# A change to a kernel

A Trainium2 kernel in raw Bass. Each change is traced through the code before it is run; then its result is given, and at the end why.

## The inputs

The reference program's inputs, by name, type and shape:

~~~text
L0_attn_x: float32 [2, 4096, 512]
L0_attn_wq: float32 [512, 512]
L0_attn_wk: float32 [512, 512]
L0_attn_wv: float32 [512, 512]
L0_attn_wo: float32 [512, 512]
L0_attn_wg1: float32 [512, 128]
L0_attn_wg2: float32 [128, 512]
L0_attn_norm_w: float32 [512]
L0_ffn_W_r: float32 [512, 512]
L0_ffn_W_k: float32 [512, 512]
L0_ffn_W_v: float32 [512, 512]
L0_ffn_mu_r: float32 [512]
L0_ffn_mu_k: float32 [512]
L0_c: float32 [2, 512]
L0_wmod: float32 [512, 3072]
~~~

## The kernel

This version passes the check below. Parts that the changes do not touch are left out, as marked.

~~~python
import concourse.bass as bass
from concourse import mybir
from contextlib import ExitStack
F32 = mybir.dt.float32
F32R = mybir.dt.float32r
I32 = mybir.dt.int32
ALU = mybir.AluOpType
ACT = mybir.ActivationFunctionType
P = 128
B, T, E = 2, 4096, 512
H = 4
KT = E // P
TB = 256
NC = TB // P
NB = B * T // TB
# ... lines 16 to 23 stand in the diff
QSCALE = float(2 * P) ** -0.5
XS = 4
def adaln_kernel(nc, x, wq, wk, wv, wo, wg1, wg2, norm_w, W_r, W_k, W_v, mu_r, mu_k, c, wmod, out):
    xf = x.rearrange("b t e -> (b t) e")
    of = out.rearrange("b t e -> (b t) e")
    x2d = nc.dram_tensor("x2_scratch", (B * T, E), F32, kind="Internal").ap()
    def sb(ctx, name, shape, dt=F32):
        return ctx.enter_context(nc.sbuf_tensor(name, shape, dt))
    def sem(ctx, name):
        return ctx.enter_context(nc.semaphore(name))
    def wait(eng, s, value):
        if not isinstance(value, int) or value > 0:
            eng.wait_ge(s, value)
    with ExitStack() as top:
        bank = [top.enter_context(nc.psum_tensor(f"bank{n}", [P, 512], F32)) for n in range(6)]
        lvl2 = top.enter_context(nc.psum_tensor("lvl2", [P, 1024], F32))
        lbank = [lvl2[:, 0:512], lvl2[:, 512:1024]]
        ident = sb(top, "ident", [P, P])
        flags = sb(top, "flags", [P, NB + 1])
        mhalf = sb(top, "mhalf", [P, NC])
        scl = [sb(top, f"scl{n}", [P, NB, KT]) for n in range(2)]
        sft = [sb(top, f"sft{n}", [P, NB, KT]) for n in range(2)]
        gab = sb(top, "gab", [P, 2 * B, E])
        vec = sb(top, "vec", [P, (B + 3) * KT])
        ffn_raw = [sb(top, f"ffn_raw{n}", [P, KT, E]) for n in range(2)]
        w_in = sem(top, "w_in")
        x2_out = [sem(top, f"x2_out{n}") for n in range(2)]
        xs = sb(top, "xs", [P, XS, NC * E])
        xn = sb(top, "xn", [P, NC, E])
        ln1, ln2 = (ln_state(top, sb, sem, f"ln{n}", xs, xn) for n in (1, 2))
        attn = ExitStack()
# ... lines 55 to 61 stand in the diff
        ffn(nc, sb, sem, wait, locals())
def ln_state(ctx, sb, sem, name, xs, xn):
    return {
        "xs": xs, "xn": xn,
        "st": sb(ctx, f"{name}_st", [P, NC, 6]), "mv": sb(ctx, f"{name}_mv", [P, NC, 2]),
        "ve": sb(ctx, f"{name}_ve", [P, NC]), "rs": sb(ctx, f"{name}_rs", [P, NC]),
        "x_in": [sem(ctx, f"{name}_x_in{n}") for n in range(2)],
        "stat": sem(ctx, f"{name}_stat"), "var": sem(ctx, f"{name}_var"), "ve_ready": sem(ctx, f"{name}_ve_ready"),
        "rstd": sem(ctx, f"{name}_rstd"), "xn_ready": sem(ctx, f"{name}_xn_ready"),
# ... lines 71 to 75 left out
def chunk(ln, n, ch):
    return ln["xs"][:, slot(n), ch * E:(ch + 1) * E].rearrange("p a e -> p (a e)")
def ln_load(sp, ln, src, n, par):
    sp.dma_start(ln["xs"][:, slot(n), :].rearrange("p a (c e) -> p (a c) e", c=NC),
                 src[rows(n), :].rearrange("(c p) e -> p c e", p=P)).then_inc(ln["x_in"][par], 16)
def ln_stats(dve, ln, n, half, par):
    dve.wait_ge(ln["x_in"][par], 16 * (half + 1))
    for ch in range(NC):
        last = dve.bn_stats(ln["st"][:, ch, :], chunk(ln, n, ch))
    last.then_inc(ln["stat"], 1)
def ln_var(dve, ln, n):
    for ch in range(NC):
        last = dve.bn_aggr(ln["mv"][:, ch, :], ln["st"][:, ch, :])
# ... lines 89 to 91 left out
def ln_rstd(pool, ln, mhalf, n):
    pool.wait_ge(ln["ve_ready"], n + 1)
    pool.tensor_tensor(out=ln["rs"][:, :], in0=ln["ve"][:, :], in1=mhalf[:, :], op=ALU.pow).then_inc(ln["rstd"], 1)
def ln_apply(dve, ln, n):
    dve.wait_ge(ln["rstd"], n + 1)
    for ch in range(NC):
        last = dve.tensor_scalar(ln["xn"][:, ch, :], chunk(ln, n, ch), ln["mv"][:, ch, 0:1], ln["rs"][:, ch:ch + 1],
# ... lines 99 to 105 stand in the diff
    COLS = (1, 0, 4, 3)
    ORDER = (1, 0, 2, 5, 4, 3)
    with ExitStack() as ctx:
        mod_raw = [sb(ctx, f"mod_raw{n}", [P, KT, E]) for n in range(3)] + env["ffn_raw"]
        mod_raw.append(mod_raw[0])
        raw = {n: sb(ctx, f"raw_{n}", [P, KT, E]) for n in "qkvo"}
        raw["g1"] = sb(ctx, "raw_g1", [P, KT, P])
        raw["g2"] = sb(ctx, "raw_g2", [P, 1, E])
        vrows = sb(ctx, "vrows", [(B + 3) * KT, P])
        cT, nw = env["vec"][:, 0:B * KT], env["vec"][:, B * KT:(B + 1) * KT]
# ... lines 116 to 118 left out
        mean_sb = sb(ctx, "mean_sb", [P, 1, E])
# ... lines 120 to 124 left out
        maskf = sb(ctx, "maskf", [P, 5, 64])
        small_in, vec_turned, vec_sb = (sem(ctx, n) for n in ("small_in", "vec_turned", "vec_sb"))
        mod_in = [sem(ctx, f"mod_in{n}") for n in range(6)]
        raw_in = {n: sem(ctx, f"raw_in_{n}") for n in ("q", "k", "v", "o", "g1", "g2")}
        sig_ready, silu_ready, mod_ready, row_sb, cols_ready, gate_rows, gates_spread = (
            sem(ctx, n) for n in ("sig_ready", "silu_ready", "mod_ready", "row_sb", "cols_ready", "gate_rows", "gates_spread"))
        const_set, step_pool = sem(ctx, "const_set"), sem(ctx, "step_pool")
        mcopy, mag, hi_done, wo_scaled, mean_ready, mean_copied, wo_centred = (
            sem(ctx, n) for n in ("mcopy", "mag", "hi_done", "wo_scaled", "mean_ready", "mean_copied", "wo_centred"))
        order = ["q", "k", "o", "v", "g1", "g2"]
        def vector_load(eng, n, src):
            eng.dma_start(vrows[(B + n) * KT:(B + n + 1) * KT, :], src.rearrange("(k p) -> k p", p=P)).then_inc(small_in, 16)
        with nc.Block() as block:
# ... lines 138 to 188 left out
            def _(pool):
# ... lines 190 to 203 left out
                for n, m in enumerate(LEVELS[:5]):
                    nb = 64 // m
# ... lines 206 to 212 left out
            def _(dve):
# ... lines 214 to 222 left out
                def cols(n):
                    dve.wait_ge(cols_ready, n + 1)
                    half = mcol[:, 2 * n:2 * n + 2, :, :]
                    dve.tensor_copy(half.rearrange("p v k b -> p (v k b)"), lvl2[:, n * 2 * KT * B:(n + 1) * 2 * KT * B]).then_inc(mcopy, 1)
# ... lines 227 to 244 left out
                dve.tensor_tensor(out=raw["o"][:, :, :], in0=raw["o"][:, :, :],
                                  in1=mean_sb[:, :, :].to_broadcast([P, KT, E]), op=ALU.subtract).then_inc(wo_centred, 1)
                dve.wait_ge(row_sb, 4)
                for n, v in enumerate(GATES):
                    dve.scalar_tensor_tensor(out=gmag[:, n, :], in0=mrow[:, v, :], scalar=-1.0, in1=mrow[:, v, :],
                                             op0=ALU.mult, op1=ALU.max)
                    last = dve.tensor_scalar(gsgn[:, n, :], mrow[:, v, :], 0.0, 2.0, ALU.is_ge, ALU.mult)
# ... lines 252 to 254 left out
                dve.wait_ge(mag, 2)
                dve.scalar_tensor_tensor(out=gmag[:, :, :], in0=gsgn[:, :, :], scalar=-1.0, in1=gmag[:, :, :],
                                         op0=ALU.add, op1=ALU.mult).then_inc(gate_rows, 1)
                for n, name in enumerate(("v", "g1", "g2", "o"), 3):
# ... lines 259 to 265 stand in the diff
                pe.wait_ge(small_in, 64)
                n = (B + 3) * KT
                pe.transpose(bank[5][:, 0:n], vrows[:, :], ident[0:n, 0:n]).then_inc(vec_turned, 1)
                pe.wait_ge(silu_ready, 1)
                def mod_rows(n):
                    v = ORDER[n]
                    pe.wait_ge(mod_in[v], 16)
                    for k in range(KT):
                        last = pe.matmul(bank[n][0:B, :], csil[:, :, k], mod_raw[n][:, k, :], start=(k == 0), stop=(k == KT - 1))
                    last.then_inc(mod_ready, 1)
                def mod_cols(n):
                    pe.wait_ge(row_sb, 2 if n == 0 else 6)
                    wait(pe, mcopy, n)
# ... lines 279 to 283 left out
                def spread(n):
                    pe.wait_ge(row_sb, 4)
                    for b in range(B):
                        pe.matmul(bank[n * B + b][:, :], sel[:, b, :], gmag[:, n, :], start=True, stop=True).then_inc(gates_spread, 1)
# ... lines 288 to 291 left out
                for k in range(KT):
                    last = pe.matmul(lvl2[:, 512:1024], mean_m[:, :], raw["o"][:, k, :], start=(k == 0), stop=(k == KT - 1))
                last.then_inc(mean_ready, 1)
                for n in range(2, 5):
                    mod_rows(n)
                pe.wait_ge(gate_rows, 1)
                spread(0)
                mod_rows(5)
# ... lines 300 to 306 stand in the diff
    with ExitStack() as ctx:
        tick = sb(ctx, "tick", [P, 1])
# ... lines 309 to 324 stand in the diff
        y = sb(ctx, "y", [P, NC, E])
        sto = sb(ctx, "sto", [P, NC, 6])
        mvo = sb(ctx, "mvo", [P, NC, 2])
# ... lines 328 to 335 stand in the diff
        rstdo, h_lo, x2_sb = (sem(ctx, n) for n in ("rstdo", "h_lo", "x2_sb"))
        def run(eng, start, body):
            start()
            body(0, 0, True, True, False)
            body(0, 1, True, True, True)
            with eng.Fori(1, NB // 2 - 1) as half:
                body(half, 0, True, True, True)
# ... lines 343 to 353 stand in the diff
                def store(n, par):
                    wait(sp, x2_sb, 2 * (n + 1))
                    sp.dma_start(x2d[rows(n), :].rearrange("(c p) e -> p c e", p=P),
                                 xs[:, slot(n), :].rearrange("p a (c e) -> p (a c) e", c=NC)).then_inc(x_out[par], 16)
                def body(half, par, has_next, has_next2, has_prev):
                    n = 2 * half + par
                    if has_next2:
                        wait(sp, x_out[par], 16 * half)
                        sp.wait_ge(ln["stat"], n + 1)
                        ln_load(sp, ln, xf, n + 2, par)
                    if not has_next:
# ... lines 365 to 372 left out
            def _(pool):
                def carry(ticks):
                    wait(pool, ticked, ticks)
                    pool.tensor_tensor(out=tick[:, :], in0=mhalf[:, 0:1], in1=mhalf[:, 0:1], op=ALU.mult).then_inc(ticked, 1)
                def rstd_o(n):
                    pool.wait_ge(ve_o, n + 1)
                    pool.tensor_tensor(out=rso[:, :], in0=veo[:, :], in1=mhalf[:, :], op=ALU.pow).then_inc(rstdo, 1)
                def h_low(n):
                    wait(pool, h_hi, n + 1)
                    pool.tensor_tensor(out=hT[1][:, :, :], in0=hF[:, :, :], in1=hT[0][:, :, :].bitcast(F32),
                                       op=ALU.subtract).then_inc(h_lo, 1)
                def add(n, ch):
                    wait(pool, y_sb, 2 * n + ch + 1)
                    carry(2 * n + ch)
                    dst = xs[:, slot(n), ch * E:(ch + 1) * E].rearrange("p a e -> p (a e)")
                    pool.tensor_tensor(out=dst, in0=dst, in1=y[:, ch, :], op=ALU.add).then_inc(x2_sb, 1)
# ... lines 389 to 406 left out
                ln_rstd(pool, ln2, mhalf, 0)
# ... lines 408 to 410 left out
            def _(act):
                def h_affine(n):
                    wait(act, h_lo, n)
                    for k in range(KT):
                        if k % 2 == 0:
                            act.wait_ge(mm["t1"], 2 * n + k // 2 + 1)
                        src = bank[5 - 5 * (k // 2)][:, (k % 2) * TB:(k % 2 + 1) * TB]
                        act.activation(hF[:, k, :], src, ACT.Identity, scale=scl[0][:, bass.ds(n, 1), k],
# ... lines 419 to 425 stand in the diff
                    act.activation(K[par][:, 4 * pair:4 * pair + 4, :].rearrange("p g t -> p (g t)"), bank[4 + pair][:, :], ACT.Sigmoid)
                    act.activation(f[:, 4 * pair:4 * pair + 4, :].rearrange("p g t -> p (g t)"), bank[4 + pair][:, :],
                                   ACT.Sigmoid, scale=-1.0).then_inc(k_f, 1)
                def v_copy(n, par, ch):
                    act.wait_ge(mm["v"], 2 * n + ch + 1)
                    act.copy(V[par][:, ch, :], bank[ch][:, :]).then_inc(v_sb, 1)
                def g1_high(n):
                    act.wait_ge(mm["g1"], n + 1)
                    act.copy(g1[0][:, :], bank[2][:, 0:TB]).then_inc(g1_hi, 1)
                def gate(n, par, ch):
                    wait(act, sto_s, 2 * (n - 1))
                    act.wait_ge(mm["gate"], 2 * n + ch + 1)
                    act.activation(og[par][:, ch, :], bank[ch][:, :], ACT.Sigmoid).then_inc(gate_sb, 1)
                def start():
                    for n, src in enumerate((env["W_r"], env["W_k"])):
                        act.dma_start(ffn_raw[n][:, :, :], src.rearrange("(k p) n -> p k n", p=P)).then_inc(w_in, 16)
# ... lines 442 to 446 left out
                    for ch in range(NC):
                        v_copy(0, 0, ch)
# ... lines 449 to 452 left out
                def body(half, par, has_next, has_next2, has_prev):
                    n = 2 * half + par
                    if has_prev:
                        for ch in range(NC):
                            act.wait_ge(mm["t2"], 2 * (n - 1) + ch + 1)
                            act.copy(ogT[0][:, ch, :, :].rearrange("p k t -> p (k t)"), bank[ch][:, :]).then_inc(ogt_hi, 1)
                    if has_next:
                        for pair in range(2):
                            q_gate(n + 1, 1 - par, pair)
# ... lines 462 to 478 stand in the diff
                        act.wait_ge(mm["kt"], 2 * n + ch + 1)
                        act.copy(Kt[:, ch, :, :].rearrange("p h t -> p (h t)"), bank[4 + ch][:, :]).then_inc(kt_sb, 1)
                    if has_next:
# ... lines 482 to 486 left out
                for ch in range(NC):
                    act.wait_ge(mm["t2"], 2 * (NB - 1) + ch + 1)
                    act.copy(ogT[0][:, ch, :, :].rearrange("p k t -> p (k t)"), bank[ch][:, :]).then_inc(ogt_hi, 1)
            @block.vector
            def _(dve):
                def h_high(n):
                    dve.wait_ge(h_full, 4 * (n + 1))
# ... lines 494 to 514 stand in the diff
                                      op=ALU.subtract).then_inc(g1_lo, 1)
                def ogt_low(n, ch):
                    dve.wait_ge(ogt_hi, 2 * n + ch + 1)
                    dve.tensor_tensor(out=ogT[1][:, ch, :, :].rearrange("p k t -> p (k t)"), in0=bank[ch][:, :],
                                      in1=ogT[0][:, ch, :, :].rearrange("p k t -> p (k t)").bitcast(F32),
                                      op=ALU.subtract).then_inc(ogt_lo, 1)
                def wo_scale(n, ch, b):
                    dve.wait_ge(mm["wo"], 2 * n + ch + 1)
                    dve.wait_ge(rstdo, n + 1)
                    wait(dve, x2_sb, 2 * (n - 1) + ch + 1)
                    dve.scalar_tensor_tensor(out=y[:, ch, :], in0=bank[3 - 2 * ch][:, :], scalar=rso[:, ch:ch + 1],
                                             in1=gab[:, bass.ds(b, 1), :].rearrange("p a e -> p (a e)"),
                                             op0=ALU.mult, op1=ALU.mult).then_inc(y_sb, 1)
                def tots(par, m):
                    cnt = G * P // m
                    off = G * P - 2 * cnt
                    t = f[:, :, :].rearrange("p g t -> p (g t)") if m == 1 else Tot[:, off:off + cnt]
                    return t.rearrange("p (n two) -> p n two", two=2)
# ... lines 533 to 588 stand in the diff
                    last.then_inc(varo, 1)
                    dve.wait_ge(varo, n + 1)
# ... lines 591 to 597 stand in the diff
                    h_high(0)
                    dve.wait_ge(mm["t1"], 2)
                    ln_apply(dve, ln, 1)
# ... lines 601 to 618 stand in the diff
                        level_update(n, par, m, idx, has_next2)
                        if m == 1 and has_prev:
# ... lines 621 to 631 stand in the diff
                            ln_stats(dve, ln, n + 2, half + 1, par)
                        if has_next2 and m == 64:
                            ln_var(dve, ln, n + 2)
                    if has_next2:
                        dve.wait_ge(mm["t1"], 2 * (n + 2))
                        ln_apply(dve, ln, n + 2)
                    if has_next:
# ... lines 639 to 641 left out
                    def gated(ch):
                        dve.wait_ge(mm["o"], 2 * n + ch + 1)
                        dve.wait_ge(gate_sb, 2 * n + ch + 1)
                        dve.tensor_tensor(out=og[par][:, ch, :], in0=bank[2][:, :], in1=og[par][:, ch, :], op=ALU.mult).then_inc(og_sb, 1)
# ... lines 646 to 650 left out
                    dve.wait_ge(level, NU * (n + 1))
                    wait(dve, s_flag, n)
# ... lines 653 to 656 left out
                    last.then_inc(s_mid, 1)
                    dve.wait_ge(mm["ds"], 2 * n + 2)
                    dve.wait_ge(s_mid, n + 1)
# ... lines 660 to 662 left out
                    last.then_inc(s_new, 1)
                    dve.wait_ge(s_new, n + 1)
                    dve.tensor_scalar(S[0][:, :, :], S[0][:, :, :], flags[:, bass.ds(n + 1, 1)], None, ALU.mult).then_inc(s_flag, 1)
# ... lines 666 to 685 left out
            def _(pe):
# ... lines 687 to 691 left out
                def t1(n):
# ... lines 693 to 708 left out
                def g1_rows():
                    product(bank[2][:, 0:TB], lambda a, s: W["g1"][a][:, s, :], lambda b, s: hT[b][:, s, :], KT).then_inc(mm["g1"], 1)
# ... lines 711 to 722 left out
                def start():
# ... lines 724 to 727 left out
                    pe.wait_ge(h_full, 4)
# ... lines 729 to 735 left out
                    pe.wait_ge(v_sb, 2)
                    for ch in range(NC):
                        gate_rows(ch)
                    pe.wait_ge(k_f, 2)
                    pe.wait_ge(gate_sb, 1)
                    t1(1)
                def body(half, par, has_next, has_next2, has_prev):
                    n = 2 * half + par
                    q, k = Q[par], K[par]
# ... lines 745 to 779 stand in the diff
                        t2(n - 1, 1 - par, 0)
                        wait(pe, y_sb, 2 * (n - 1))
                        t2(n - 1, 1 - par, 1)
                    if has_next:
                        pe.wait_ge(h_lo, n + 2)
# ... lines 785 to 798 stand in the diff
                    level_product(4)
                    if has_next:
                        pe.wait_ge(h_full, 4 * (n + 2))
                        rows_of("k", 1, 4, "k")
                    level_product(5)
                    if has_next:
                        pe.wait_ge(gate_sb, 2 * (n + 1))
                        wait(pe, ogt_lo, 2 * n)
                        v_rows(0)
                    level_product(6)
                    if has_next:
                        v_rows(1)
                    level_product(7)
                    if has_next:
                        pe.wait_ge(q_sb, 2 * (n + 2))
                        g1_rows()
                    if has_prev and has_next:
                        wait(pe, s_mid, n)
                        wo_rows(n - 1, 0)
                    pe.wait_ge(level, NU * (n + 1))
                    if has_next:
                        pe.wait_ge(k_f, 2 * (n + 2))
                    for ch in range(NC):
                        for h in range(H):
                            last = pe.transpose(bank[4 + ch][:, h * P:(h + 1) * P], k[:, h * NC + ch, :], ident[:, :])
                        last.then_inc(mm["kt"], 1)
                    if has_next:
                        pe.wait_ge(g1_lo, n + 2)
                        for ch in range(NC):
                            pe.wait_ge(v_sb, 2 * (n + 1) + ch + 1)
                            gate_rows(ch)
# ... lines 830 to 840 stand in the diff
                        pe.wait_ge(g1_lo, n + 2)
                    output(0)
                    if has_prev:
                        pe.wait_ge(y_sb, 2 * (n - 1) + 1)
                    elif has_next:
                        pe.wait_ge(q_sb, 2 * (n + 2))
                    for ch in range(NC):
                        pe.wait_ge(kt_sb, 2 * n + ch + 1)
                        if ch == 1:
                            pe.wait_ge(kt_sb, 2 * n + 1)
                        for h in range(H):
                            last = pe.matmul(bank[3 + ch][:, h * P:(h + 1) * P], Kt[:, ch, h, :], V[par][:, ch, h * P:(h + 1) * P],
                                             start=True, stop=True)
                        last.then_inc(mm["ds"], 1)
                    if has_next2:
                        pe.wait_ge(kt_sb, 2 * (n + 1))
                        pe.wait_ge(gate_sb, 2 * (n + 1) + 1)
                        t1(n + 2)
                    if has_prev and has_next:
                        pe.wait_ge(gate_sb, 2 * (n + 2))
                        wo_rows(n - 1, 1)
                    pe.wait_ge(s_mid, n + 1)
# ... lines 863 to 868 left out
                for ch in range(NC):
                    pe.wait_ge(s_mid, NB)
# ... lines 871 to 873 left out
def ffn(nc, sb, sem, wait, env):
    ident, flags, mhalf = (env[n] for n in ("ident", "flags", "mhalf"))
# ... lines 876 to 880 left out
    with ExitStack() as ctx:
# ... lines 882 to 886 left out
        ln, x2_out, xs, xn = (env[n] for n in ("ln2", "x2_out", "xs", "xn"))
# ... lines 888 to 900 left out
        mm = {n: sem(ctx, f"fmm_{n}") for n in ("t", "k", "r", "v")}
# ... lines 902 to 914 left out
        with nc.Block() as block:
# ... lines 916 to 959 left out
            def _(act):
# ... lines 961 to 968 left out
                def high(n, name):
                    ready, used, part, full, done = ((xk_f, "k", xk, xk32, xk_hi) if name == "k" else
# ... lines 971 to 1012 left out
            def _(dve):
                def shift(n, name):
# ... lines 1015 to 1018 left out
                    dst, mu, s = (xk32, muk, xk_f) if name == "k" else (xr32, mur, xr_f)
# ... lines 1020 to 1027 left out
                def low(n, name):
                    part, full, hi_s, lo_s = (xk, xk32, xk_hi, xk_lo) if name == "k" else (xr, xr32, xr_hi, xr_lo)
# ... lines 1030 to 1052 left out
                def body(half, par, has_next, has_next2, has_prev):
                    n = 2 * half + par
                    for pair in range(2):
                        part = rl[:, 2 * pair:2 * pair + 2, :]
# ... lines 1057 to 1060 left out
                    for pair in range(2):
                        part = rl[:, 2 * pair:2 * pair + 2, :]
# ... lines 1063 to 1162 left out
~~~

## The check

Each version is built for the chip and then run in the instruction-level simulator with its race detector on. The run must end, and the outputs must be finite and agree with the reference within bounds. A version can fail by a data race, a semaphore race, a deadlock, NaN or inf, wrong values, a read of memory that it has not written, or a refusal by the build. The simulator fills memory that was never written with NaN and refuses most reads of bytes that still belong to an earlier tile.

## Change 1, to the kernel above

~~~diff
--- before.py
+++ after.py
@@ -16,8 +16,9 @@
 BPB = NB // B
 G = H * NC
 LEVELS = [1, 2, 4, 8, 16, 32, 64]
-NL = len(LEVELS) + 1
-NM = 8
+NL = len(LEVELS)
+NM = 6
+QB = P // 32
 NU = len(LEVELS)
 EPS = 1e-5
 FLOOR = 0.25
@@ -55,7 +56,8 @@
         W = {}
         for name, kt, n in (("q", KT, E), ("k", KT, E), ("v", KT, E), ("o", KT, E), ("g1", KT, P), ("g2", 1, E)):
             W[name] = [sb(attn, f"w{name}_{part}", [P, kt, n], F32R) for part in ("hi", "lo")]
-        masks = sb(attn, "masks", [P, 5, 64], I32)
+        masks = sb(attn, "masks", [P, 5, 16], I32)
+        ident32 = sb(attn, "ident32", [P, 32])
         setup(nc, sb, sem, wait, locals())
         attend(nc, sb, sem, wait, locals())
         attn.close()
@@ -99,7 +101,8 @@
                                  ALU.subtract, ALU.mult)
     last.then_inc(ln["xn_ready"], 1)
 def setup(nc, sb, sem, wait, env):
-    bank, lvl2, ident, flags, mhalf, masks = (env[n] for n in ("bank", "lvl2", "ident", "flags", "mhalf", "masks"))
+    bank, lvl2, ident, flags, mhalf, masks, ident32 = (
+        env[n] for n in ("bank", "lvl2", "ident", "flags", "mhalf", "masks", "ident32"))
     scl, sft, gab, W, ln = (env[n] for n in ("scl", "sft", "gab", "W", "ln1"))
     wmod, c = env["wmod"], env["c"]
     GATES = (2, 5)
@@ -259,7 +262,10 @@
                     low(name, n)
                 cols(1)
                 dve.wait_ge(step_pool, 5 + 2 * 5)
-                dve.tensor_copy(masks[:, :, :], maskf[:, :, :])
+                for b in range(QB):
+                    quad = slice(32 * b, 32 * b + 32)
+                    dve.tensor_copy(masks[quad, :, :], maskf[quad, :, 16 * b:16 * b + 16])
+                    dve.tensor_copy(ident32[quad, :], ident[quad, quad])
             @block.tensor
             def _(pe):
                 pe.wait_ge(const_set, 3)
@@ -300,7 +306,8 @@
                 spread(1)
                 mod_cols(1)
 def attend(nc, sb, sem, wait, env):
-    bank, lvl2, lbank, ident, flags, mhalf, masks = (env[n] for n in ("bank", "lvl2", "lbank", "ident", "flags", "mhalf", "masks"))
+    bank, lbank, ident, flags, mhalf, masks, ident32 = (
+        env[n] for n in ("bank", "lbank", "ident", "flags", "mhalf", "masks", "ident32"))
     W, gab, scl, sft, xf, x2d = (env[n] for n in ("W", "gab", "scl", "sft", "xf", "x2d"))
     ffn_raw, w_in, ln = env["ffn_raw"], env["w_in"], env["ln1"]
     ln2, x_out, xs, xn = (env[n] for n in ("ln2", "x2_out", "xs", "xn"))
@@ -309,16 +316,17 @@
         ticked = sem(ctx, "ticked")
         hF = sb(ctx, "hF", [P, KT, TB])
         hT = [sb(ctx, f"hT_{part}", [P, KT, TB], F32R) for part in ("hi", "lo")]
-        Qx = [sb(ctx, f"Q{n}", [P, G, P + P // 2]) for n in range(2)]
-        Q, Qo = [t[:, :, 0:P] for t in Qx], [t[:, :, P:P + P // 2] for t in Qx]
+        Qx = [sb(ctx, f"Q{n}", [P, G, QB, 48]) for n in range(2)]
+        Q, Qo = [t[:, :, :, 0:32] for t in Qx], [t[:, :, :, 32:48] for t in Qx]
+        Qf = sb(ctx, "Qf", [P, G, P])
         K = [sb(ctx, f"K{n}", [P, G, P]) for n in range(2)]
         f = sb(ctx, "f", [P, G, P])
         V = [sb(ctx, f"V{n}", [P, NC, E]) for n in range(2)]
         og = [sb(ctx, f"og{n}", [P, NC, E]) for n in range(2)]
         g1 = [sb(ctx, f"g1_{part}", [P, TB], F32R) for part in ("hi", "lo")]
-        eq = sb(ctx, "eq", [P, E])
         Tot = sb(ctx, "Tot", [P, G * P])
         A = sb(ctx, "A", [P, G, P])
+        A32 = sb(ctx, "A32", [P, G, 32])
         Kt = sb(ctx, "Kt", [P, NC, H, P])
         S = [sb(ctx, f"S{n}", [P, H, P]) for n in range(NC)]
         ogT = [sb(ctx, f"ogT_{part}", [P, NC, KT, P], F32R) for part in ("hi", "lo")]
@@ -328,8 +336,8 @@
         veo = sb(ctx, "veo", [P, NC])
         rso = sb(ctx, "rso", [P, NC])
         mm = {n: sem(ctx, f"mm_{n}") for n in ("t1", "q", "k", "v", "g1", "gate", "lvl", "kt", "o", "ds", "t2", "wo")}
-        h_full, q_sig, k_f, v_sb, g1_hi, gate_sb, kt_sb, ogt_hi, merged_act = (
-            sem(ctx, n) for n in ("h_full", "q_sig", "k_f", "v_sb", "g1_hi", "gate_sb", "kt_sb", "ogt_hi", "merged_act"))
+        h_full, q_sig, k_f, v_sb, g1_hi, gate_sb, kt_sb, ogt_hi, merged_act, qf_sb = (
+            sem(ctx, n) for n in ("h_full", "q_sig", "k_f", "v_sb", "g1_hi", "gate_sb", "kt_sb", "ogt_hi", "merged_act", "qf_sb"))
         h_hi, q_sb, qodd, f_eq, f_sb, level, merged, g1_lo, ogt_lo, s_mid, s_new, og_sb, sto_s, varo, ve_o, y_sb, s_flag = (
             sem(ctx, n) for n in ("h_hi", "q_sb", "qodd", "f_eq", "f_sb", "level", "merged", "g1_lo", "ogt_lo",
                                   "s_mid", "s_new", "og_sb", "sto_s", "varo", "ve_o", "y_sb", "s_flag"))
@@ -343,11 +351,10 @@
                 body(half, 1, True, True, True)
             body(NB // 2 - 1, 0, True, False, True)
             body(NB // 2 - 1, 1, False, False, True)
-        def level_bank(idx):
-            return lbank[idx % 2]
-        NEAR = [(slice(0, 4), lvl2[:, :].rearrange("p (b c) -> p b c", b=2)[:, :, 0:3 * P]),
-                (slice(4, 6), bank[3][:, :].rearrange("p (b c) -> p b c", b=1)[:, :, 0:3 * P]),
-                (slice(6, 8), bank[4][:, :].rearrange("p (b c) -> p b c", b=1)[:, :, 0:3 * P])]
+        def level_bank(idx, par):
+            return lbank[(idx + par) % 2]
+        def near(par):
+            return level_bank(1, par)[:, 0:G * 48].rearrange("p (g t) -> p g t", g=G)
         with nc.Block() as block:
             @block.sync
             def _(sp):
@@ -419,7 +426,8 @@
                                        bias=sft[0][:, bass.ds(n, 1), k]).then_inc(h_full, 1)
                 def q_gate(n, par, pair):
                     act.wait_ge(mm["q"], 2 * n + pair + 1)
-                    act.activation(Q[par][:, 4 * pair:4 * pair + 4, :], bank[2 + pair][:, :].rearrange("p (g t) -> p g t", t=P),
+                    act.activation(Q[par][:, 4 * pair:4 * pair + 4, :, :],
+                                   bank[2 + pair][:, :].rearrange("p (g b t) -> p g b t", b=QB, t=32),
                                    ACT.Sigmoid).then_inc(q_sig, 1)
                 def k_and_f(n, par, pair):
                     act.wait_ge(mm["k"], 2 * n + pair + 1)
@@ -462,17 +470,23 @@
                         for pair in range(2):
                             k_and_f(n + 1, 1 - par, pair)
                         v_copy(n + 1, 1 - par, 0)
+                    act.wait_ge(merged, NM * (n + 1))
+                    wait(act, mm["o"], 2 * n)
+                    for b in range(QB):
+                        quad = slice(32 * b, 32 * b + 32)
+                        last = act.copy(A[quad, :, quad], A32[quad, :, :])
+                    last.then_inc(merged_act, 1)
+                    act.wait_ge(mm["lvl"], NL * n + 6)
+                    src = level_bank(6, par)[:, 0:G * 32].rearrange("p (g t) -> p g t", g=G)
+                    for q in range(2):
+                        last = act.copy(A[64 * q:64 * q + 32, :, 64 * q + 32:64 * q + 64], src[64 * q:64 * q + 32, :, :])
+                    last.then_inc(merged_act, 1)
+                    if has_next:
+                        v_copy(n + 1, 1 - par, 1)
+                    act.wait_ge(level, NU * n + 6)
+                    act.copy(Qf[:, :, 0:64].rearrange("p g (b t) -> p g b t", b=2), Q[par][:, :, 0:2, :]).then_inc(qf_sb, 1)
                     act.wait_ge(mm["lvl"], NL * n + 7)
-                    act.wait_ge(merged, NM * (n + 1))
-                    src = level_bank(6).rearrange("p (g t) -> p g t", g=G)
-                    for q in range(2):
-                        last = act.copy(A[64 * q:64 * q + 32, :, 64 * q + 32:64 * q + 64],
-                                        src[64 * q:64 * q + 32, :, 32 * q:32 * q + 32])
-                    last.then_inc(merged_act, 1)
-                    if has_next:
-                        v_copy(n + 1, 1 - par, 1)
-                    act.wait_ge(mm["lvl"], NL * n + 8)
-                    act.copy(A[0:64, :, 64:128], level_bank(7).rearrange("p (g t) -> p g t", g=G)[0:64, :, :]).then_inc(merged_act, 1)
+                    act.copy(A[0:64, :, 64:128], level_bank(7, par).rearrange("p (g t) -> p g t", g=G)[0:64, :, :]).then_inc(merged_act, 1)
                     if has_next:
                         g1_high(n + 1)
                     for ch in range(NC):
@@ -494,21 +508,24 @@
                     dve.tensor_copy(hT[0][:, :, :], hF[:, :, :]).then_inc(h_hi, 1)
                 def q_silu(n, par, pair):
                     dve.wait_ge(q_sig, 2 * n + pair + 1)
-                    dst = Q[par][:, 4 * pair:4 * pair + 4, :]
-                    dve.scalar_tensor_tensor(out=dst, in0=bank[2 + pair][:, :].rearrange("p (g t) -> p g t", t=P), scalar=QSCALE, in1=dst,
+                    dst = Q[par][:, 4 * pair:4 * pair + 4, :, :]
+                    dve.scalar_tensor_tensor(out=dst, in0=bank[2 + pair][:, :].rearrange("p (g b t) -> p g b t", b=QB, t=32),
+                                             scalar=QSCALE, in1=dst,
                                              op0=ALU.mult, op1=ALU.mult).then_inc(q_sb, 1)
-                def f_signed(n, par, pair):
+                def f_signed(n, par, pair, eq):
                     dve.wait_ge(k_f, 2 * n + pair + 1)
                     dst = f[:, 4 * pair:4 * pair + 4, :].rearrange("p g t -> p (g t)")
                     wait(dve, f_sb, 2 * n + pair)
-                    dve.tensor_scalar(eq[:, :], dst, 0.5, 2.0, ALU.is_equal, ALU.mult).then_inc(f_eq, 1)
+                    dve.tensor_scalar(eq, dst, 0.5, 2.0, ALU.is_equal, ALU.mult).then_inc(f_eq, 1)
                     dve.wait_ge(f_eq, 2 * n + pair + 1)
-                    dve.scalar_tensor_tensor(out=dst, in0=eq[:, :], scalar=-1.0, in1=dst,
+                    dve.scalar_tensor_tensor(out=dst, in0=eq, scalar=-1.0, in1=dst,
                                              op0=ALU.add, op1=ALU.mult).then_inc(f_sb, 1)
                 def q_odd(n, par):
                     dve.wait_ge(f_sb, 2 * (n + 1))
                     dve.wait_ge(q_sb, 2 * (n + 1))
-                    dve.tensor_tensor(out=Qo[par], in0=Q[par][:, :, 1::2], in1=f[:, :, 1::2], op=ALU.mult).then_inc(qodd, 1)
+                    dve.tensor_tensor(out=Qo[par], in0=Q[par][:, :, :, 1::2],
+                                      in1=f[:, :, :].rearrange("p g (b t) -> p g b t", b=QB)[:, :, :, 1::2],
+                                      op=ALU.mult).then_inc(qodd, 1)
                 def g1_low(n):
                     dve.wait_ge(g1_hi, n + 1)
                     dve.tensor_tensor(out=g1[1][:, :], in0=bank[2][:, 0:TB], in1=g1[0][:, :].bitcast(F32),
@@ -533,56 +550,52 @@
                 def level_update(n, par, m, idx, has_next2):
                     nb = G * P // (2 * m)
                     t = tots(par, m)
+                    dve.wait_ge(mm["lvl"], NL * n + idx)
+                    if idx <= 5:
+                        dve.wait_ge(merged, NM * n + idx)
                     if m == 1:
-                        dve.wait_ge(mm["lvl"], NL * n + 2)
                         dve.wait_ge(qodd, n + 1)
-                        dve.wait_ge(merged, NM * n + 1)
-                        tq, tk = Q[par].rearrange("p g (n two) -> p g n two", two=2), K[par][:, :, 0::2]
+                        tq, tk = Q[par].rearrange("p g b (n two) -> p g b n two", two=2), K[par][:, :, 0::2]
                         fe = f[:, :, 0::2]
-                        dve.tensor_tensor(out=tq[:, :, :, 1], in0=Qo[par], in1=fe, op=ALU.mult)
-                        dve.tensor_tensor(out=tq[:, :, :, 0], in0=tq[:, :, :, 0], in1=fe, op=ALU.mult)
+                        fq = f[:, :, :].rearrange("p g (b t) -> p g b t", b=QB)[:, :, :, 0::2]
+                        dve.tensor_tensor(out=tq[:, :, :, :, 1], in0=Qo[par], in1=fq, op=ALU.mult)
+                        dve.tensor_tensor(out=tq[:, :, :, :, 0], in0=tq[:, :, :, :, 0], in1=fq, op=ALU.mult)
                         dve.tensor_tensor(out=tk, in0=tk, in1=f[:, :, 1::2], op=ALU.mult).then_inc(level, 1)
-                        first_merge(0).then_inc(merged, 1)
-                        diagonal(1)
-                        diagonal(2).then_inc(merged, 1)
-                        dve.wait_ge(merged, NM * n + 3)
                         dve.tensor_tensor(out=Tot[:, 0:G * P // 2].rearrange("p (g n) -> p g n", g=G), in0=fe,
                                           in1=f[:, :, 1::2], op=ALU.mult)
-                        first_merge(1)
-                        first_merge(2).then_inc(merged, 1)
+                        level_merge(n, par, 1, 1)
                         return
                     cnt2 = G * P // (2 * m)
                     off2 = G * P - 2 * cnt2
-                    dve.wait_ge(mm["lvl"], NL * n + idx + 1)
                     dve.wait_ge(level, NU * n + idx - 1)
-                    if idx <= 5:
-                        dve.wait_ge(merged, NM * n + idx + 2)
                     if m == 64 and has_next2:
                         dve.wait_ge(ln["stat"], n + 3)
                     dve.tensor_tensor(out=Tot[:, off2:off2 + cnt2], in0=t[:, :, 0], in1=t[:, :, 1], op=ALU.mult)
-                    q = Q[par].rearrange("p g (n two m) -> p g n two m", two=2, m=m)[:, :, :, 1, :]
-                    tq = t[:, :, 0:1].rearrange("p (g n) one -> p g n one", g=G).to_broadcast([P, G, nb // G, m])
+                    if m <= 16:
+                        q = Q[par].rearrange("p g b (n two m) -> p (g b) n two m", two=2, m=m)[:, :, :, 1, :]
+                        tq = t[:, :, 0:1].rearrange("p (g n) one -> p g n one", g=G * QB).to_broadcast([P, G * QB, 16 // m, m])
+                    else:
+                        c = m // 32
+                        q = Q[par].rearrange("p g (n two c) t -> p (g n) two c t", two=2, c=c)[:, :, 1, :, :]
+                        tq = t[:, :, 0:1].unsqueeze(2).to_broadcast([P, nb, c, 32])
                     k = K[par][:, :, :].rearrange("p g t -> p (g t)").rearrange("p (n two m) -> p n two m", two=2, m=m)[:, :, 0, :]
-                    dve.tensor_tensor(out=q, in0=q, in1=tq, op=ALU.mult)
+                    if m == 64:
+                        wait(dve, mm["o"], 2 * n)
+                        dve.tensor_tensor(out=Qf[:, :, 64:128].rearrange("p g (c t) -> p g c t", c=2), in0=q, in1=tq, op=ALU.mult)
+                    else:
+                        dve.tensor_tensor(out=q, in0=q, in1=tq, op=ALU.mult)
                     dve.tensor_tensor(out=k, in0=k, in1=t[:, :, 1:2].to_broadcast([P, nb, m]), op=ALU.mult).then_inc(level, 1)
-                def level_merge(n, m, idx):
-                    nb = 64 // m
-                    dst = A[:, :, :].rearrange("p g (n two m) -> p g n two m", two=2, m=m)[:, :, :, 1, :]
-                    src = level_bank(idx).rearrange("p (g n m) -> p g n m", g=G, m=m)
+                def level_merge(n, par, m, idx):
+                    nb = 16 // m
+                    dst = A32[:, :, :].rearrange("p g (n two m) -> p g n two m", two=2, m=m)[:, :, :, 1, :]
+                    src = near(par)[:, :, 32:48] if m == 1 else level_bank(idx, par)[:, 0:G * 16].rearrange("p (g t) -> p g t", g=G)
                     msk = masks[:, idx - 1, :].rearrange("p (n m) -> p n m", m=m).unsqueeze(1).to_broadcast([P, G, nb, m])
-                    dve.copy_predicated(dst, msk, src).then_inc(merged, 1)
-                def diagonal(part):
-                    groups, src = NEAR[part]
-                    nb = src.shape[1]
-                    return dve.tensor_tensor(out=A[:, groups, :].rearrange("p (b g) t -> p b g t", b=nb),
-                                             in0=src.rearrange("p b (g t) -> p b g t", g=2)[:, :, :, 0:P],
-                                             in1=ident[:, :].unsqueeze(1).unsqueeze(1).to_broadcast([P, nb, 2, P]), op=ALU.mult)
-                def first_merge(part):
-                    groups, src = NEAR[part]
-                    nb = src.shape[1]
-                    return dve.copy_predicated(A[:, groups, :].rearrange("p (b g) (n two) -> p b g n two", b=nb, two=2)[:, :, :, :, 1],
-                                               masks[:, 0, :].unsqueeze(1).unsqueeze(1).to_broadcast([P, nb, 2, P // 2]),
-                                               src.rearrange("p b (g t) -> p b g t", g=2)[:, :, :, P:P + P // 2])
+                    dve.copy_predicated(dst, msk, src.rearrange("p g (n m) -> p g n m", m=m)).then_inc(merged, 1)
+                def diagonal(n, par):
+                    dve.wait_ge(mm["lvl"], NL * n + 1)
+                    wait(dve, merged_act, 3 * (n - 1) + 1)
+                    dve.tensor_tensor(out=A32[:, :, :], in0=near(par)[:, :, 0:32],
+                                      in1=ident32[:, :].unsqueeze(1).to_broadcast([P, G, 32]), op=ALU.mult).then_inc(merged, 1)
                 def gated_var(n):
                     for ch in range(NC):
                         last = dve.bn_aggr(mvo[:, ch, :], sto[:, ch, :])
@@ -591,7 +604,7 @@
                     dve.tensor_scalar(veo[:, :], mvo[:, :, 1], EPS, None, ALU.add).then_inc(ve_o, 1)
                 def start():
                     dve.memset(S[0][:, :, :], 0.0)
-                    dve.memset(lvl2[:, :], 0.0)
+                    dve.memset(A[:, :, :], 0.0)
                     ln_stats(dve, ln, 1, 0, 1)
                     dve.wait_ge(ln["stat"], 2)
                     ln_var(dve, ln, 1)
@@ -601,18 +614,15 @@
                     for pair in range(2):
                         q_silu(0, 0, pair)
                     for pair in range(2):
-                        f_signed(0, 0, pair)
+                        f_signed(0, 0, pair, y[:, 0, :])
                     q_odd(0, 0)
                     g1_low(0)
                     h_high(1)
                 def body(half, par, has_next, has_next2, has_prev):
                     n = 2 * half + par
                     prev_b = (n - 1) // BPB if has_prev else 0
-                    dve.wait_ge(mm["lvl"], NL * n + 1)
                     wait(dve, sto_s, 2 * n)
-                    wait(dve, mm["o"], 2 * n)
-                    wait(dve, merged_act, 2 * n)
-                    diagonal(0).then_inc(merged, 1)
+                    diagonal(n, par)
                     if has_prev:
                         gated_var(n - 1)
                     for idx, m in enumerate(LEVELS, 1):
@@ -621,11 +631,12 @@
                             ogt_low(n - 1, 0)
                             ogt_low(n - 1, 1)
                         if 1 < m <= 16:
-                            level_merge(n, m, idx)
+                            level_merge(n, par, m, idx)
                         if has_next and m in (2, 4):
                             q_silu(n + 1, 1 - par, m // 4)
                         if has_next and m in (8, 16):
-                            f_signed(n + 1, 1 - par, m // 16)
+                            dve.wait_ge(mm["t1"], 2 * (n + 2))
+                            f_signed(n + 1, 1 - par, m // 16, xn[:, 0, :])
                         if has_next and m == 16:
                             q_odd(n + 1, 1 - par)
                         if has_next2 and m == 32:
@@ -745,35 +756,37 @@
                     def level_product(idx):
                         m = LEVELS[idx - 1]
                         pe.wait_ge(level, NU * n + idx - 1)
-                        pe.wait_ge(merged, NM * n + (2 if idx <= 3 else idx + 1))
-                        dst = level_bank(idx)
+                        if idx == 2:
+                            wait(pe, merged_act, 3 * n)
+                        else:
+                            pe.wait_ge(merged, NM * n + idx - 1)
+                        dst = level_bank(idx, par)
                         for g in range(G):
                             if m <= 16:
-                                for b in range(2):
-                                    part = dst[64 * b:64 * b + 64, g * 64 + 32 * b:g * 64 + 32 * b + 32]
-                                    tokens = slice(64 * b, 64 * b + 64)
-                                    rhs = q[:, g, tokens].rearrange("p (n two m) -> p n two m", two=2, m=m)[:, :, 1, :]
-                                    last = pe.matmul(part.rearrange("p (n m) -> p n m", m=m), k[:, g, tokens], rhs,
+                                for b in range(QB):
+                                    quad = slice(32 * b, 32 * b + 32)
+                                    rhs = q[:, g, b, :].rearrange("p (n two m) -> p n two m", two=2, m=m)[:, :, 1, :]
+                                    last = pe.matmul(dst[quad, g * 16:g * 16 + 16].rearrange("p (n m) -> p n m", m=m), k[:, g, quad], rhs,
                                                      start=True, stop=True)
                             elif m == 32:
-                                for b in range(2):
-                                    last = pe.matmul(dst[64 * b:64 * b + 32, g * 64 + 32 * b:g * 64 + 32 * b + 32],
-                                                     k[:, g, 64 * b:64 * b + 32], q[:, g, 64 * b + 32:64 * b + 64], start=True, stop=True)
+                                for b in (0, 2):
+                                    quad = slice(32 * b, 32 * b + 32)
+                                    last = pe.matmul(dst[quad, g * 32:(g + 1) * 32], k[:, g, quad], q[:, g, b + 1, :], start=True, stop=True)
                             else:
-                                last = pe.matmul(dst[0:64, g * 64:(g + 1) * 64], k[:, g, 0:64], q[:, g, 64:128], start=True, stop=True)
+                                for b in (0, 1):
+                                    quad = slice(32 * b, 32 * b + 32)
+                                    last = pe.matmul(dst[quad, g * 64:(g + 1) * 64].rearrange("p (c t) -> p c t", c=2),
+                                                     k[:, g, quad], q[:, g, 2:4, :], start=True, stop=True)
                         last.then_inc(mm["lvl"], 1)
                     pe.wait_ge(q_sb, 2 * (n + 1))
                     pe.wait_ge(k_f, 2 * (n + 1))
                     pe.wait_ge(qodd, n + 1)
-                    wait(pe, merged_act, 2 * n)
-                    wait(pe, s_new, n)
-                    for part, (groups, dst) in enumerate(NEAR):
-                        for g in range(groups.start, groups.stop):
-                            o = g - groups.start
-                            last = pe.matmul(dst[:, o // 2, 3 * P // 2 * (o % 2):3 * P // 2 * (o % 2 + 1)], k[:, g, :],
-                                             Qx[par][:, g, :], start=True, stop=True)
-                        if part != 1:
-                            last.then_inc(mm["lvl"], 1)
+                    wait(pe, merged_act, 3 * n - 1)
+                    for g in range(G):
+                        for b in range(QB):
+                            quad = slice(32 * b, 32 * b + 32)
+                            last = pe.matmul(near(par)[quad, g, :], k[:, g, quad], Qx[par][:, g, b, :], start=True, stop=True)
+                    last.then_inc(mm["lvl"], 1)
                     if has_prev:
                         if has_next:
                             pe.wait_ge(h_full, 4 * (n + 2))
@@ -785,14 +798,14 @@
                         wait(pe, og_sb, 2 * n)
                         rows_of("q", 0, 2, "q")
                     level_product(2)
-                    if has_next:
-                        pe.wait_ge(merged, NM * n + 4)
+                    wait(pe, s_mid, n)
+                    if has_next:
                         rows_of("q", 1, 2, "q")
                     else:
-                        pe.wait_ge(merged, NM * n + 4)
                         wo_rows(n - 1, 0)
                     level_product(3)
                     if has_next:
+                        wait(pe, s_new, n)
                         rows_of("k", 0, 4, "k")
                     else:
                         wo_rows(n - 1, 1)
@@ -830,11 +843,12 @@
                     def output(ch):
                         for h in range(H):
                             g = h * NC + ch
-                            pe.matmul(bank[2][:, h * P:(h + 1) * P], q[:, g, :], S[ch][:, h, :], start=True, stop=False)
+                            pe.matmul(bank[2][:, h * P:(h + 1) * P], Qf[:, g, :], S[ch][:, h, :], start=True, stop=False)
                             last = pe.matmul(bank[2][:, h * P:(h + 1) * P], A[:, g, :], V[par][:, ch, h * P:(h + 1) * P],
                                              start=False, stop=True)
                         last.then_inc(mm["o"], 1)
-                    pe.wait_ge(merged_act, 2 * (n + 1))
+                    pe.wait_ge(merged_act, 3 * (n + 1))
+                    pe.wait_ge(qf_sb, n + 1)
                     wait(pe, s_flag, n)
                     pe.wait_ge(v_sb, 2 * (n + 1))
                     if has_next:
~~~

### Trace

1. Hunks in order.
- `NL` 8→7, `NM` 8→6, `QB`=4.
- `masks` becomes [P,5,16]; `ident32` is new; setup fills both per quadrant.
- `Qx` becomes [P,8,4,48]; `Qf`, `A32`, `qf_sb` are new; `eq` is gone.
- `level_bank` takes `par`; `near` replaces `NEAR` (banks 3 and 4 freed).
- ACT: 4-D `q_gate`, three copies into `A`, a copy into `Qf`.
- DVE: 4-D `q_silu` and `q_odd`; `eq` borrowed from `y` or `xn`; new `level_update`, `level_merge`, `diagonal`; memset of `A` replaces memset of `lvl2`.
- PE: 32-wide products, a new `s_mid` wait, a moved `s_new` wait, `output` reads `Qf`.

2. Does SBUF fit? Bytes per partition:
- Top: 512+132+8+2048+8192+80+16384+16384+4096+160 = 47996.
- `W` 73728, `masks` 320, `ident32` 128, running total 122172.
- attend: hF 4096, hT 8192, Qx 12288, Qf 4096, K 8192, f 4096, V 8192, og 8192, g1 2048, Tot 4096, A 4096, A32 1024, Kt 4096, S 4096, ogT 8192, y 4096, small 84 = 89172.
- Total 211344. The Trainium skill, "SBUF — State Buffer", gives about 208 KiB usable, about 212,800 bytes. Margin is about 1,500 before padding, spread over roughly twenty small tensors. Setup shrinks by 832.

3. Counts per block. `mm["lvl"]`: near plus levels 2..7 = 7 = NL. `merged`: `diagonal` 1, merges for m=1,2,4,8,16 give 2..6 = NM. `merged_act`: three increments. `level`: 7. Every constant agrees.

4. Level banks. For par=0: near lb1, L2 lb0, L3 lb1, L4 lb0, L5 lb1, L6 lb0, L7 lb1; par=1 is mirrored.
- Near of block n reuses the L6 bank of n−1. `wait(pe, merged_act, 3 * n - 1)` is skipped at n=0 (−1), is 2 at n=1 (the L6 copy) and 92 at n=31.
- L2 reuses L7's bank: `merged_act ≥ 3n`, the L7 copy.
- L3..L7 wait `merged ≥ 6n+2..6n+6`, the merge that read the bank two levels back; L3's 6n+2 covers both `near` reads.
- DVE reads follow `mm["lvl"] ≥ 7n+idx`; ACT reads follow 7n+6 and 7n+7. No two engines meet on one bank.

5. Is unwritten PSUM read now that the `lvl2` memset is gone? Near writes 4 quadrants × 384 columns and reads the same. L2..L5 write and read 4 quadrants × 128 columns. L6 writes partitions 0:32 and 64:96, 256 columns, exactly `src[64*q:64*q+32]`. L7 writes partitions 0:64, 512 columns. All are `start=True, stop=True`, so cleared bits cost nothing.

6. `A32` and `A`.
- `diagonal` writes all of `A32` after `merged_act ≥ 3(n−1)+1`, the previous ACT read. Each merge follows `merged ≥ 6n+idx` in `level_update`.
- ACT copies after `merged ≥ 6(n+1)` and `mm["o"] ≥ 2n`. They fill four diagonal blocks, blocks (0,1) and (2,3), and [0:64, 64:128].
- The lower blocks keep the zero from `dve.memset(A…)`, which stands ahead of the first `merged` increment on DVE's strict FIFO queue. `output` waits `merged_act ≥ 3(n+1)`. Every byte has a writer.

7. `Qf`. Columns 0:64 are copied after `level ≥ 7n+6` (m=32, the last update of those tokens), with the earlier `mm["o"]` wait on ACT covering the previous readers. Columns 64:128 are written at m=64 after `wait(dve, mm["o"], 2 * n)`. PE waits `qf_sb ≥ n+1` and `level ≥ 7(n+1)`. `q_gate(n+2)` rewrites `Q[par]` only after `mm["q"]`, which PE raises behind both of those waits.

8. `Tot` at m=1 lost `merged ≥ 8n+3`. Its write precedes the merge that gives 6n+2, and m=2 waits for 6n+2 before reading. ACT's rewrite of `f` needs `mm["k"]`, issued after `level_product(3)`, which waits for the same 6n+2. That one count closes both directions.

9. Borrowed `eq`.
- In `start`, `y[:,0,:]` is written before it is read, and `q_odd` waits `f_sb ≥ 2` long before `wo_scale`.
- In the body, `xn` holds block n+1 until `t1(n+1)` ends. `mm["t1"] ≥ 2(n+2)` is 4 at n=0 (`t1(1)` in `start`) and 64 at n=30 (`t1(31)` in body 29).
- `ln_apply(n+2)` follows `q_odd`'s wait `f_sb ≥ 2(n+2)`. The ln2 use of `xn` is in lines left out; the last `f_signed` is in body 30.

10. Removed waits on PE: `s_new ≥ n` before near and `merged ≥ 8n+4`. Both guarded banks 3 and 4. Now `rows_of("q",1…)` follows `s_mid ≥ n` and `rows_of("k",0…)` follows `s_new ≥ n`. In body 31, `wo_rows(30,0)` into bank 3 also follows `s_mid`. `t2` writes banks 0 and 1; its definition is left out. The DVE's dropped `mm["o"]` and `merged_act` waits guarded `A`, which DVE no longer writes in the body.

11. Is there a cycle? ACT reaches `merged ≥ 6n+6` after `v_copy(n+1,…,0)`, which needs L5 then `v_rows(0)`. DVE's m=16 merge needs only L5 and `k_f` pair 0, issued earlier on ACT. ACT's `level ≥ 7n+6` needs L6 and `k_f` pair 1, both already possible. L7 needs `level ≥ 7n+6` and `merged ≥ 6n+6`, neither behind ACT. No loop forms.

12. Shapes and values.
- m≤16: `(g b)` merges because 192 = 4·48; `q` and `tq` are both [P,32,16/m,m].
- m=32: `(g n)` has strides 192 and 96; [P,16,1,32] with nb=16.
- m=64: [P,8,2,32] into `Qf` [P,8,2,32].
- The odd tokens of quadrant b are columns 16b..16b+16 of the 64, matching the `maskf` slice.
- `ident32` reads `ident` after `cols(1)`, which waits on PE, which waited for `const_set`.

13. Operand legality. The matmuls at b=3 write PSUM partitions 96:128. The Trainium skill, "TensorE: Matmul & The Clock Gate", names 0/32/64/96 as tile positions and takes the column tile from the output's start partition; 96 is among them. That page also notes a quadrant-3 bug in the weight-bus table, yet reports a measured 4×4 packing. `copy_predicated` and `diagonal` take one PSUM input, with SBUF operands starting at partition 0. `q_silu` now passes three free dims to `scalar_tensor_tensor`; strides 192, 48, 1 collapse to [16,32], and `in0` is contiguous. The Trainium skill does not say how many dims that instruction accepts, so this stays an open risk and not a shown fault.

14. Weighing. No race, cycle, unwritten read or wrong index follows from the printed lines. What remains is a possible refusal by the build: the 4-D `scalar_tensor_tensor`, the matmul output at partition 96, and the margin of about 1,500 bytes. The riskiest new access is `xn[:,0,:]` as scratch, closed by `dve.wait_ge(mm["t1"], 2 * (n + 2))`. The forecast is a pass, with refusal the likeliest alternative.

Verdict before the run: it passes the check (chance of passing: 58 in 100).

### Result

The version passed the check. It also gave the right result on a Trainium2 chip.

## Why change 1 passed

A near version failed with a data race:

~~~text
RaceCondition: Single-core race (core 0)
READ(Tot) without proper synchronization with prior op WRITE(Tot) which is DVE instruction #69, but this READ is only synchronized with DVE instructions through #68.
Prior Instruction I-1014 : DVE TensorTensor out=[dt.float32@Tot_set:[[1024, 128], [1, 512]]] in=[dt.float32@f_set:[[1024, 128], [2, 512]], dt.float32@f_set+1:[[1024, 128], [2, 512]]] op=AluOpType.mult 
Current Instruction I-1018 : DVE TensorTensor wait:S[level]>=1 out=[dt.float32@Tot_set+512:[[1024, 128], [1, 256]]] in=[dt.float32@Tot_set:[[1024, 128], [2, 256]], dt.float32@Tot_set+1:[[1024, 128], [2, 256]]] op=AluOpType.mult 
~~~

From that version to this one:

~~~diff
--- before.py
+++ after.py
@@ -562,7 +562,7 @@
                         dve.tensor_tensor(out=tq[:, :, :, :, 0], in0=tq[:, :, :, :, 0], in1=fq, op=ALU.mult)
                         dve.tensor_tensor(out=tk, in0=tk, in1=f[:, :, 1::2], op=ALU.mult).then_inc(level, 1)
-                        level_merge(n, par, 1, 1)
                         dve.tensor_tensor(out=Tot[:, 0:G * P // 2].rearrange("p (g n) -> p g n", g=G), in0=fe,
                                           in1=f[:, :, 1::2], op=ALU.mult)
+                        level_merge(n, par, 1, 1)
                         return
                     cnt2 = G * P // (2 * m)
~~~

The weakest place is `Tot` between the first two levels, a read after a write on DVE alone. At `m == 1` DVE writes `Tot[:, 0:G * P // 2]` with no increment of its own. At m=2 it reads those 512 columns and writes 256 from column 512. The `level` increment sits on the `tk` product, ahead of the write, so `level ≥ 7n+1` does not cover it.

The cover is `level_merge(n, par, 1, 1)`, placed after the write: it raises `merged` to 6n+2, and `dve.wait_ge(merged, NM * n + idx)` at idx=2 waits for that value. Before the change, `first_merge(2)` and the wait for 8n+4 did this.

The near version put the merge ahead of the write. Its message shows I-1014 writing 512 columns of `Tot` as DVE instruction #69, and I-1018, with `level>=1` (block 0), synchronized only through #68, the number just before the write; in that version's code the merge stands just before the write.

The rule: a DVE read of what DVE wrote needs a wait on a semaphore raised at or after the write, or a drain between them, even on one engine. The Trainium skill, "VectorE: DVE Perf Modes", measures stale reads between consecutive DVE ops without a semaphore, and says one intervening DVE op also removes them. In block 0 the printed lines put none between this pair. The near version on a chip: not run.

The trace in hindsight. Step 8 decided it: the `Tot` write precedes the merge giving 6n+2, which m=2 awaits. Step 14 ranked `xn` riskiest instead.

Step 11 is false in "needs only L5 and `k_f` pair 0": DVE first also waits on `q_sig` (both pairs), `mm["t1"] ≥ 2(n+2)` and, past block 0, `ogt_hi`. Its "neither behind ACT" is also false as written: `merged ≥ 6n+6` and `level ≥ 7n+6` both depend on `q_sig` and `k_f`, which ACT raises, though it raises them ahead of its own waits on `merged` and `level`. The run ended, so no cycle formed.

The total 211344 and the margin of about 1,500 recount. The build and the chip run settle the space, the 4-D `scalar_tensor_tensor` and the matmul output at partition 96.

Steps 9, 10 and 12 rested partly on left-out lines: `t1`, `rows_of`, `t2`, the DVE reads behind `s_mid` and `s_new`, and `maskf`.

To carry over. When a raw Bass change regroups DVE instructions and renumbers their semaphores, take each write that carries no increment and find the later increment on that engine that its reader waits for. Check that this increment still stands after the write in the code.
